# Graph layer: edge MLP, mean by source node, node MLP, residual, normalisation

A Trainium2 kernel in Tile, and a series of changes to it. Each change is traced through the code, then its result is given.

The fast path walks over blocks of 13 edge tiles in five epochs. For each block SP loads edge features and a 64-row window of node data, DVE turns destinations into one-hot columns and computes each edge's slot, PE and ACT form the hidden rows in `orows`, and Pool scatters them to DRAM row buffers by `rowidx`. Full steps of those buffers are read back and summed per node into `part`, and a node stage then finishes the output. The first `NEAR` groups get their window from `near`; later groups read destinations relative to their window from `relt` and projected node rows from `ytab`. `manual_schedule` keeps the listed engines in code order, tracked accesses and explicit edges supply the waits, and a flag selects `general_path` when the slot bounds fail.

## The inputs

The reference program's inputs, by name, type and shape:

~~~text
x: float32 [6250, 64]
src: int32 [206250]
dst: int32 [206250]
edge_attr_64: float32 [206250, 64]
L0_gnn_u: float32 [1, 16]
L0_gnn_W1a: float32 [128, 128]
L0_gnn_b1a: float32 [128]
L0_gnn_W1b: float32 [64, 128]
L0_gnn_b1b: float32 [64]
L0_gnn_W2a: float32 [128, 128]
L0_gnn_b2a: float32 [128]
L0_gnn_W2b: float32 [64, 128]
L0_gnn_b2b: float32 [64]
L0_gnn_Wr: float32 [64, 128]
L0_gnn_br: float32 [64]
~~~

## The kernel

This version passes the check below. Parts that the changes do not touch are left out, as marked.

~~~python
from contextlib import ExitStack
import concourse.bass as bass
import concourse.tile as tile
from concourse import mybir
from concourse._compat import with_exitstack
from concourse.masks import make_identity
F32 = mybir.dt.float32
BF16 = mybir.dt.bfloat16
I32 = mybir.dt.int32
U16 = mybir.dt.uint16
AF = mybir.ActivationFunctionType
ALU = mybir.AluOpType
PSUM = bass.MemoryType.PSUM
DRAM = bass.MemoryType.DRAM
P = 128
EPS = 1e-5
GRP = 52
SUB = 4
RUNS = 4
RED = 8
@with_exitstack
def general_path(
# ... lines 23 to 39 left out
):
    nc = tc.nc
    N, D = x.shape
    H = w1aT.shape[1]
    E = src.shape[0]
    NT = E // P
    NB = N // P + 1
    assert E % P == 0 and N % P != 0 and 2 * D == P and H == P
    NS = -(-(NT + NB) // (RUNS * RED)) * RUNS * RED
    RUN = NS // RUNS
    NPAD = NS - NT
    W = D + 2
    const = ctx.enter_context(tc.tile_pool(name="const", bufs=1))
    dram = ctx.enter_context(tc.tile_pool(name="dram", bufs=1, space=DRAM))
    rows = dram.tile([P * NS, W], F32, name="rows")
    sums = dram.tile([P * NS, D + 1], F32, name="sums")
    by_edge = ctx.enter_context(ExitStack())
    ep = by_edge.enter_context(tc.tile_pool(name="edge", bufs=1))
    src_i = ep.tile([P, NT], I32, name="src_i")
    nc.sync.dma_start(src_i, src.rearrange("(p t) -> p t", p=P))
    dst_i = ep.tile([P, NT], I32, name="dst_i")
    nc.scalar.dma_start(dst_i, dst.rearrange("(p t) -> p t", p=P))
    ident = const.tile([P, P], F32, name="ident")
    make_identity(nc, ident)
    iota_i = const.tile([P, P], I32, name="iota_i")
    nc.gpsimd.iota(iota_i, pattern=[[1, P]], base=0, channel_multiplier=0)
    iota = const.tile([P, P], F32, name="iota")
    nc.vector.tensor_copy(iota, iota_i)
    diff_i = const.tile([P, P], I32, name="diff_i")
    nc.gpsimd.iota(diff_i, pattern=[[1, P]], base=0, channel_multiplier=-1)
    before = const.tile([P, P], F32, name="before")
    nc.vector.tensor_scalar(before, diff_i, 0.0, None, op0=ALU.is_gt)
    ones = const.tile([P, P], F32, name="ones")
    nc.vector.memset(ones, 1.0)
    part_i = const.tile([P, 1], I32, name="part_i")
    nc.gpsimd.iota(part_i, pattern=[[0, 1]], base=0, channel_multiplier=NS)
    q = ep.tile([P, NPAD], F32, name="q")
    nc.gpsimd.iota(q, pattern=[[P, NPAD]], base=0, channel_multiplier=1, allow_small_or_imprecise_dtypes=True)
    t_f = ep.tile([P, NS], F32, name="t_f")
    nc.gpsimd.iota(t_f, pattern=[[1, NS]], base=0, channel_multiplier=0, allow_small_or_imprecise_dtypes=True)
    padrow = const.tile([P, W], F32, name="padrow")
    nc.vector.memset(padrow, 0.0)
    nc.vector.memset(padrow[:, D + 1 : D + 2], -1.0)
    eps = const.tile([P, 1], F32, name="eps")
    nc.vector.memset(eps, EPS)
    def load(ap, name):
        t = const.tile(list(ap.shape), F32, name=name)
        nc.scalar.dma_start(t, ap)
        return t
    def column(ap, name):
        t = const.tile([ap.shape[0], 1], F32, name=name)
        nc.scalar.dma_start(t, ap.rearrange("(p o) -> p o", o=1))
        return t
    def row(ap, name):
        t = const.tile([P, ap.shape[0]], F32, name=name)
        nc.scalar.dma_start(t, bass.AP(tensor=ap.tensor, offset=ap.offset, ap=[[0, P], [1, ap.shape[0]]]))
        return t
# ... lines 97 to 104 left out
    mp = by_edge.enter_context(tc.tile_pool(name="msg", bufs=ahead + 1))
    edge_v = edge.rearrange("(p t) f -> p t f", p=P)
    msgs = {}
    def loads(g):
        msg = mp.tile([P, GRP, 2 * D], F32, name="msg")
# ... lines 110 to 121 left out
    hi = ep.tile([P, NT], BF16, name="hi")
    aux = ep.tile([P, NT, 2], F32, name="aux")
    rowidx = ep.tile([P, NT], I32, name="rowidx")
    padidx = ep.tile([P, NPAD], I32, name="padidx")
    keep = const.tile([P, NS], F32, name="keep")
    lastidx = const.tile([P, NB], I32, name="lastidx")
    cross = const.tile([P, RUNS - 1, NB], F32, name="cross")
    running = [const.tile([P, NB], F32, name=f"running{i}") for i in range(2)]
    def to_rows(idx, slot_i, n, pool):
        a = pool.tile([P, n], I32, name="slot_lo")
        nc.vector.tensor_scalar(a, slot_i, P - 1, None, op0=ALU.bitwise_and)
        b = pool.tile([P, n], I32, name="slot_hi")
        nc.vector.tensor_scalar(b, slot_i, 7, None, op0=ALU.arith_shift_right)
        nc.vector.scalar_tensor_tensor(idx, a, float(NS), b, op0=ALU.mult, op1=ALU.add)
    with tc.tile_pool(name="sort", bufs=1) as sp, tc.tile_pool(name="sort_ps", bufs=1, space=PSUM) as spp:
        tmp_i = sp.tile([P, NT], I32, name="tmp_i")
        nc.vector.tensor_scalar(tmp_i, src_i, 7, None, op0=ALU.arith_shift_right)
        nc.vector.tensor_copy(hi, tmp_i)
        lo_i = sp.tile([P, NT], I32, name="lo_i")
# ... lines 141 to 143 left out
        cnt = sp.tile([P, NB], F32, name="cnt")
        mask0 = sp.tile([P, NT], BF16, name="mask0")
# ... lines 146 to 149 left out
        ps = spp.tile([P, 2, NB], F32, name="cnt_ps")
        nc.tensor.matmul(ps[:, 0, :], before, cnt, start=True, stop=True)
        nc.tensor.matmul(ps[:, 1, :], ones, cnt, start=True, stop=True)
        total = sp.tile([P, NB], F32, name="total")
        nc.vector.tensor_copy(total, ps[:, 1, :])
        tiles_i = sp.tile([P, NB], I32, name="tiles_i")
        nc.vector.tensor_scalar(tiles_i, total, 1.0, float(P - 1), op0=ALU.max, op1=ALU.add)
        tiles_s = sp.tile([P, NB], I32, name="tiles_s")
        nc.vector.tensor_scalar(tiles_s, tiles_i, 7, None, op0=ALU.arith_shift_right)
        tiles = sp.tile([P, NB], F32, name="tiles")
        nc.vector.tensor_copy(tiles, tiles_s)
        ends = sp.tile([P, NB], F32, name="ends")
        nc.vector.tensor_tensor_scan(ends, ones[:, :NB], tiles, 0.0, op0=ALU.mult, op1=ALU.add)
        starts = sp.tile([P, NB], F32, name="starts")
# ... lines 164 to 166 left out
        last = sp.tile([P, NB], F32, name="last")
        nc.vector.tensor_scalar(last, ends, -1.0, None, op0=ALU.add)
        part_f = sp.tile([P, 1], F32, name="part_f")
        nc.vector.tensor_copy(part_f, part_i)
        nc.vector.tensor_scalar(lastidx, last, part_f, None, op0=ALU.add)
        pads = sp.tile([P, NB], F32, name="pads")
        nc.vector.scalar_tensor_tensor(pads, tiles, float(P), total, op0=ALU.mult, op1=ALU.subtract)
        padend = sp.tile([P, NB], F32, name="padend")
        nc.vector.tensor_tensor_scan(padend, ones[:, :NB], pads, 0.0, op0=ALU.mult, op1=ALU.add)
        padstart = sp.tile([P, NB], F32, name="padstart")
        nc.vector.tensor_sub(padstart, padend, pads)
        pslot = sp.tile([P, NPAD], F32, name="pslot")
        nc.vector.tensor_copy(pslot, q)
        pedge = sp.tile([P, NPAD], F32, name="pedge")
# ... lines 181 to 185 left out
        pslot_i = sp.tile([P, NPAD], I32, name="pslot_i")
# ... lines 187 to 200 left out
    CH = min(8, ngrp)
    with (
        tc.tile_pool(name="slot", bufs=2) as slp,
        tc.tile_pool(name="slot1", bufs=1) as slp1,
        tc.tile_pool(name="orow", bufs=2) as op,
        tc.tile_pool(name="ew", bufs=3) as ew,
        tc.tile_pool(name="eps", bufs=2, space=PSUM) as eps_p,
    ):
        one16 = slp1.tile([P, CH * GRP], U16, name="one16")
        nc.vector.memset(one16, 1)
        state = {"i": 0}
        def slots(c0, c1):
            n = c1 - c0
            was, now = running[state["i"]], running[1 - state["i"]]
            state["i"] = 1 - state["i"]
            slot = slp1.tile([P, n], F32, name="slot", padded_shape=[P, CH * GRP])
            for b in range(NB):
                mask = slp.tile([P, n], U16, name="mask", padded_shape=[P, CH * GRP])
                nc.vector.tensor_scalar(mask, hi[:, c0:c1], float(b), None, op0=ALU.is_equal)
                scan = slp.tile([P, n], F32, name="scan", padded_shape=[P, CH * GRP])
                nc.vector.tensor_tensor_scan(
                    scan, one16[:, :n], mask, was[:, b : b + 1], op0=ALU.mult, op1=ALU.add
                )
                if b == 0:
                    nc.vector.tensor_copy(slot, scan)
                else:
                    nc.vector.copy_predicated(slot, mask, scan)
                if c1 < NT:
                    nc.scalar.copy(now[:, b : b + 1], scan[:, n - 1 : n])
            slot_i = slp1.tile([P, n], I32, name="slot_i", padded_shape=[P, CH * GRP])
            nc.vector.tensor_copy(slot_i, slot)
            to_rows(rowidx[:, c0:c1], slot_i, n, slp1)
        def scatter(idx, data):
            s = nc.gpsimd.indirect_dma_start(
                out=rows,
                out_offset=bass.IndirectOffsetOnAxis(ap=idx, axis=0),
                in_=data,
                in_offset=None,
            )
            tc.declare_no_dep(s.ins, group="slots", reason="each slot is written once")
            tc.add_to_no_dep_group("slots", s.ins)
        def edges(g):
            msg = msgs.pop(g)
            orow = op.tile([P, GRP, W], F32, name="orow")
            nc.scalar.copy(orow[:, :, D:], aux[:, g * GRP : (g + 1) * GRP, :])
            for k0 in range(0, GRP, SUB):
                tr = eps_p.tile([P, SUB * P], F32, name="tr")
                for j in range(SUB):
                    nc.tensor.transpose(tr[:, j * P : (j + 1) * P], msg[:, k0 + j, :], ident)
                mT = ew.tile([P, SUB * P], F32, name="mT")
                nc.vector.tensor_copy(mT, tr)
                p1 = eps_p.tile([P, SUB * P], F32, name="p1")
                nc.tensor.matmul(p1, w1a_t, mT, start=True, stop=True)
                h1 = ew.tile([P, SUB * P], F32, name="h1")
                nc.scalar.activation(h1, p1, AF.Relu, bias=b1a_t)
                p2 = eps_p.tile([P, SUB, D], F32, name="p2")
                for j in range(SUB):
                    nc.tensor.matmul(p2[:, j, :], h1[:, j * P : (j + 1) * P], w1b_t, start=True, stop=True)
                nc.vector.tensor_add(
                    orow[:, k0 : k0 + SUB, :D], p2, b1b_t[:, None, :].to_broadcast([P, SUB, D])
                )
            for k in range(GRP):
                t = g * GRP + k
                scatter(rowidx[:, t : t + 1], orow[:, k, :])
# ... lines 265 to 281 left out
    NF = N // P
    REM = N - NF * P
    np_ = ctx.enter_context(tc.tile_pool(name="node", bufs=1))
    zin = np_.tile([P, NB, 2 * D], F32, name="zin")
# ... lines 286 to 288 left out
    agg = np_.tile([P, NB, D + 1], F32, name="agg")
    ends_at = np_.tile([P, RUNS, D + 1], F32, name="ends_at")
    rows_v = rows.rearrange("(p r t) f -> p r t f", p=P, r=RUNS)
    sums_v = sums.rearrange("(p r t) f -> p r t f", p=P, r=RUNS)
    with (
        tc.tile_pool(name="rd", bufs=3) as rp,
        tc.tile_pool(name="rd_ps", bufs=6, space=PSUM) as rpp,
    ):
        was = None
        for t0 in range(0, RUN, RED):
            rt = rp.tile([P, RUNS, RED, W], F32, name="rt")
            nc.sync.dma_start(rt, rows_v[:, :, t0 : t0 + RED, :])
            oh = rp.tile([P, RUNS, RED, P], F32, name="oh")
# ... lines 302 to 307 left out
            acc = rp.tile([P, RUNS, RED, D + 1], F32, name="acc")
            for j in range(RED):
                ps = rpp.tile([P, RUNS, D + 1], F32, name="sum_ps")
# ... lines 311 to 324 left out
    with (
        tc.tile_pool(name="node1", bufs=1) as n1,
        tc.tile_pool(name="nw", bufs=3) as nw,
        tc.tile_pool(name="nw_ps", bufs=2, space=PSUM) as nps,
    ):
# ... lines 330 to 336 left out
        for r in range(RUNS - 1):
            part = n1.tile([P, NB, D + 1], F32, name="part")
# ... lines 339 to 345 left out
        xb = n1.tile([P, NB, D], F32, name="xb")
        nc.vector.tensor_add(xb, zin[:, :, :D], br_t[:, None, :].to_broadcast([P, NB, D]))
        rc = n1.tile([P, NB], F32, name="rc")
        y = n1.tile([P, NB, D], F32, name="y")
        mv = n1.tile([P, NB, 2], F32, name="mv")
        for b0 in range(0, NB, SUB):
# ... lines 352 to 358 left out
            tr = nps.tile([P, SUB * P], F32, name="ntr")
            for j in range(n):
                nc.tensor.transpose(tr[:, j * P : (j + 1) * P], zin[:, b0 + j, :], ident)
            zT = nw.tile([P, SUB * P], F32, name="zT")
            nc.vector.tensor_copy(zT[:, : n * P], tr[:, : n * P])
            p1 = nps.tile([P, SUB * P], F32, name="np1")
            nc.tensor.matmul(p1[:, : n * P], w2a_t, zT[:, : n * P], start=True, stop=True)
            z1 = nw.tile([P, SUB * P], F32, name="z1")
            nc.scalar.activation(z1[:, : n * P], p1[:, : n * P], AF.Relu, bias=b2a_t)
            p2 = nps.tile([D, SUB * P], F32, name="np2")
            nc.tensor.matmul(p2[:, : n * P], w2b_t, z1[:, : n * P], start=True, stop=True)
            z2 = nw.tile([D, SUB * P], F32, name="z2")
            nc.scalar.activation(z2[:, : n * P], p2[:, : n * P], AF.Identity, bias=b2b_t)
            p3 = nps.tile([P, SUB, D], F32, name="np3")
            for j in range(n):
                js = slice(j * P, (j + 1) * P)
                nc.tensor.matmul(p3[:, j, :], z2[:, js], wrz_t, start=True, stop=False)
                nc.tensor.matmul(p3[:, j, :], zT[:D, js], wrx_t, start=False, stop=True)
            nc.vector.tensor_add(y[:, bs, :], p3[:, :n, :], xb[:, bs, :])
            st = nw.tile([P, SUB, 6], F32, name="st")
# ... lines 379 to 381 left out
        rstd = n1.tile([P, NB], F32, name="rstd")
# ... lines 383 to 390 left out
NG = 13
WIN = 64
STEP = 77
EPOCHS = (82, 17, 14, 7, 4)
NEAR = 8
Y_AHEAD = 32
HEAD = 117
FULL = (4, 8, 12, 16, 18)
BIG = 2.0**20
LATE = 4
BUFS = 3
RD = 6
SUMS, TILES = 3, 14
SEG = 9
PRE = 6
ROWS, EDGES, READS = 5, 4, 9
SPREAD = 4.8
EARLY = 14
CLEAR = 4
FAR = -1000.0
def order_of(ngr):
    return [i * STEP % ngr for i in range(ngr)]
@with_exitstack
def fast_path(
# ... lines 415 to 435 left out
):
    nc = tc.nc
    D, N = xT.shape
    H = w1aT.shape[1]
    NT = srcT.shape[1]
    E = NT * P
    NB = N // P + 1
    NGR = NT // NG
    REM = N - (NB - 1) * P
    NE = len(EPOCHS)
    W = H + 2
    BLK = NG
    HALF = -(-NB // 2)
    T = BLK + 1
# ... lines 450 to 454 left out
        def __init__(self, epoch, at, lo, hi):
            self.epoch, self.at, self.lo, self.hi = epoch, at, lo, hi
    def by_bin(of_bin, of_rest):
        return [of_bin] * (NB - 1) + [of_rest]
    def edges_of(b, n):
        nodes = min(N, (b + 1) * P) - b * P
        mean = n * BLK * P * nodes * (1 / N - 1 / E)
        return nodes, mean, SPREAD * mean**0.5
    def low_of(b, n):
        _, mean, dev = edges_of(b, n)
        return max(0, int(mean - dev)) // P
# ... lines 466 to 471 left out
        def top_of(b):
            nodes, mean, dev = edges_of(b, n)
            own = [
                min((g + 1) * N / NGR, b * P + nodes) - max(g * N / NGR, b * P)
                for g in taken
            ]
            own = sum(v for v in own if v > 0)
            rest = E % N if b == NB - 1 and NGR - 1 in taken else 0
            return -(-int(mean + own + rest + dev + 2 * SPREAD) // P)
# ... lines 481 to 492 left out
    PADT = max(c - l for ep_ in epochs[:BUFS] for c, l in zip(ep_.cap, ep_.low))
    STRIDE = max(epochs[0].cap) * P
    for e, ep_ in enumerate(epochs[BUFS:]):
        assert all(a >= b for a, b in zip(epochs[e % BUFS].cap, ep_.cap))
    const = ctx.enter_context(tc.tile_pool(name="fconst", bufs=1))
    dram = ctx.enter_context(tc.tile_pool(name="fdram", bufs=1, space=DRAM))
    buffers = [dram.tile([NB * STRIDE, W], F32, name=f"rows{i}") for i in range(BUFS)]
    for e, ep_ in enumerate(epochs):
        ep_.rows = buffers[e % BUFS]
    relt = dram.tile([NGR, NG * P], BF16, name="relt")
    ytab = dram.tile([NB * P, H], F32, name="ytab")
    by_edge = ctx.enter_context(ExitStack())
    ep = by_edge.enter_context(tc.tile_pool(name="fedge", bufs=1))
    base_i = const.tile([1, NGR], I32, name="base_i")
    nc.sync.dma_start(base_i, first.rearrange("(o g) -> o g", o=1))
    rt_all = ep.tile([P, READS, RD * W], F32, name="rt")
    rts = [rt_all[:, i, :].rearrange("p (t f) -> p t f", f=W) for i in range(READS)]
    def lent(i, n):
        return rt_all.rearrange("p i f -> p (i f)")[:, i : i + n]
    src_i = lent(0, NT).bitcast(I32)
    nc.sync.dma_start(src_i[:, :HEAD], srcT[:, :HEAD])
    near_i = const.tile([P, NEAR], I32, name="near_i")
    nc.sync.dma_start(near_i[D:, :], first[:NEAR].rearrange("(o g) -> o g", o=1).to_broadcast([WIN, NEAR]))
    def load(ap, name):
        t = const.tile(list(ap.shape), F32, name=name)
        nc.sync.dma_start(t, ap)
        return t
    def column(ap, name):
        t = const.tile([ap.shape[0], 1], F32, name=name)
        nc.sync.dma_start(t, ap.rearrange("(p o) -> p o", o=1))
        return t
    w1x_t = const.tile([D + 1, H], F32, name="w1x_t")
    nc.scalar.dma_start(w1x_t[:D, :], w1aT[:D])
    nc.scalar.dma_start(w1x_t[D:, :], b1a.rearrange("(o p) -> o p", o=1))
    MV = 4
    mvs = const.tile([P, MV, H], F32, name="mv")
    nc.scalar.dma_start(mvs[:D], w1aT[D:, None, :].to_broadcast([D, MV, H]))
    mv = [mvs[:, i, :] for i in range(MV)]
    zT = const.tile([P, NB * P], F32, name="zT")
    near = lent(2 * NT + NG * P * 3 // 2, NEAR * WIN).rearrange("p (g w) -> p g w", w=WIN)
    nc.vector.memset(zT[:D, N:], 0.0)
    iota_i = const.tile([P, P], I32, name="iota_i")
    nc.gpsimd.iota(iota_i, pattern=[[1, P]], base=0, channel_multiplier=0)
    diff_i = const.tile([P, P], I32, name="diff_i")
    nc.gpsimd.iota(diff_i, pattern=[[1, P]], base=0, channel_multiplier=-1)
    eye_b = const.tile([P, P], F32, name="eye_b")
    nc.vector.tensor_scalar(eye_b, diff_i, 0.0, BIG, op0=ALU.is_equal, op1=ALU.mult)
    ones = const.tile([P, P], F32, name="ones")
    nc.vector.memset(ones, 1.0)
    part_i = const.tile([P, 1], I32, name="part_i")
    nc.gpsimd.iota(part_i, pattern=[[0, 1]], base=0, channel_multiplier=1)
    part_f = const.tile([P, 1], F32, name="part_f")
    nc.vector.tensor_copy(part_f, part_i)
    nc.gpsimd.memset(near[: D + 1], 1.0)
    for e, ep_ in enumerate(epochs):
        ep_.tot = const.tile([P, 2 * HALF], F32, name=f"tot{e}")
    win_i = const.tile([1, NGR], I32, name="win_i")
    nc.vector.tensor_scalar(win_i, base_i, float(N - WIN), None, op0=ALU.min)
    hi = ep.tile([P, NT], BF16, name="hi")
    lo = ep.tile([P, NT], BF16, name="lo")
    rowidx = ep.tile([P, NT], I32, name="rowidx")
    def bins(c0, c1):
        tmp_i = lent(NT, NT)[:, c0:c1].bitcast(I32)
        nc.vector.tensor_scalar(tmp_i, src_i[:, c0:c1], 7, None, op0=ALU.arith_shift_right)
        nc.vector.tensor_copy(hi[:, c0:c1], tmp_i)
        nc.vector.tensor_scalar(tmp_i, src_i[:, c0:c1], P - 1, None, op0=ALU.bitwise_and)
        nc.scalar.copy(lo[:, c0:c1], tmp_i)
    ident = const.tile([P, P], F32, name="ident")
    make_identity(nc, ident)
    padrow = const.tile([P, PADT * W], F32, name="padrow")
    nc.gpsimd.memset(padrow, 0.0)
    eps = const.tile([P, 1], F32, name="eps")
    nc.gpsimd.memset(eps, EPS)
    part = const.tile([P, NB, H + 1], F32, name="part")
    with (
        tc.tile_pool(name="orow", bufs=1) as op,
        tc.tile_pool(name="oh", bufs=3) as ohp,
        tc.tile_pool(name="node", bufs=4) as nodep,
        tc.tile_pool(name="cps", bufs=1, space=PSUM) as cpp,
        tc.tile_pool(name="slotp", bufs=1, space=PSUM) as slpp,
        tc.tile_pool(name="sps", bufs=2, space=PSUM) as spp,
        tc.tile_pool(name="hps", bufs=3, space=PSUM) as hp,
    ):
        by_slot = ctx.enter_context(ExitStack())
        rp = by_slot.enter_context(tc.tile_pool(name="rhs", bufs=1))
        slp = by_slot.enter_context(tc.tile_pool(name="slot", bufs=2))
        slp1 = by_slot.enter_context(tc.tile_pool(name="slot1", bufs=1))
        orows = [op.tile([P, BLK, W], F32, name=f"orow{i}") for i in range(ROWS)]
        for r in orows:
            nc.gpsimd.memset(r[:, :, H], 1.0)
        rhss = [rp.tile([P, NG * P], F32, name=f"rhs{i}") for i in range(EDGES)]
        def edges(g):
            nc.sync.dma_start(rhss[g % EDGES][:D, :], edgeT[:, g * NG * P : (g + 1) * NG * P])
        dst_i = lent(2 * NT, NG * P)[:NGR].bitcast(I32)
        rel = lent(2 * NT + NG * P, NG * P // 2)[:NGR].bitcast(BF16)
        out_of = const.tile([P, 2], F32, name="out_of")
        nc.vector.memset(out_of, 0.0)
        at_i = const.tile([NGR, 1], I32, name="at_i")
        at_f = const.tile([NGR, 1], F32, name="at_f")
        def load_x():
            half = NB // 2 * P
            nc.sync.dma_start(
                zT[D : D + 1, :].rearrange("o (b p) -> o b p", p=P), ones[:1, None, :].to_broadcast([1, NB, P])
            )
            nc.sync.dma_start(zT[:D, :half], xT[:, :half])
            nc.sync.dma_start(zT[:D, half:N], xT[:, half:])
        def load_dst():
            nc.sync.dma_start(at_i, first.rearrange("(g o) -> g o", o=1))
            nc.sync.dma_start(dst_i, dst.rearrange("(g e) -> g e", e=NG * P))
        def places_in_windows():
            nc.vector.tensor_scalar(at_f, at_i, float(N - WIN), None, op0=ALU.min)
            nc.vector.tensor_scalar(rel, dst_i, at_f, None, op0=ALU.subtract)
            nc.sync.dma_start(relt, rel)
        yv = ytab.rearrange("(b p) h -> p b h", p=P)
        def y_rows(b_lo, b_hi):
            for b0 in range(b_lo, b_hi, SUB):
                n = min(SUB, b_hi - b0)
                ps = hp.tile([P, SUB, H], F32, name="h_ps")
                for j in range(n):
                    b = b0 + j
                    nc.tensor.matmul(
                        ps[:, j, :], zT[: D + 1, b * P : (b + 1) * P], w1x_t, start=True, stop=True
                    )
                nc.scalar.copy(part[:, b0 : b0 + n, :H], ps[:, :n, :])
                if b0 + n == NB or (b0 + n) % (4 * SUB) == 0:
                    c0 = b0 // (4 * SUB) * (4 * SUB)
                    nc.scalar.dma_start(yv[:, c0 : b0 + n, :], part[:, c0 : b0 + n, :H])
        steady = cpp.tile([P, 512], F32, name="ramp")
# ... lines 621 to 628 left out
        one_w = const.tile([P, P], BF16, name="one_w")
        nc.vector.memset(one_w, 1.0)
        before_w = const.tile([P, P], BF16, name="before_w")
# ... lines 632 to 640 left out
        none_b = const.tile([P, 2 * HALF], BF16, name="none_b")
        nc.vector.memset(none_b, 0.0)
        NBAD = 5 + 5 * NE + 2 * len(FULL)
        bad = const.tile([P, NBAD], F32, name="bad")
        nc.vector.memset(bad, 0.0)
        early = const.tile([P, 2 * HALF], F32, name="early")
        places = {}
        def place(lo, hi_):
            if (lo, hi_) not in places:
                places[lo, hi_] = const.tile([P, hi_ - lo], F32, name=f"place{lo}_{hi_}")
                for t0, n in tiles_of(lo, hi_):
                    at = slp.tile([P, 1], F32, name="at")
# ... lines 653 to 657 left out
        def unused(ep_):
            st = ep_.steps[-1]
            for i, (b0, b1) in enumerate(((0, NB - 1), (NB - 1, NB))):
                n, c = b1 - b0, st.hi[b0] - st.lo[b0]
                m = const.tile([P, n * c], BF16, name=f"unused{epochs.index(ep_)}_{i}")
# ... lines 663 to 669 left out
        def wrong(tot, tiles, sign, pool):
            for b0, b1 in ((0, NB - 1), (NB - 1, NB)):
                if tiles[b0] > 0:
                    over = pool.tile([P, NB], F32, name="over")
# ... lines 674 to 678 left out
        def tiles_of(lo, hi_):
            t0 = lo
            while t0 < hi_:
                n = -(-(hi_ - t0) // -(-(hi_ - t0) // RD))
                yield t0, n
                t0 += n
        hads = {}
        def bins_of(k):
            ep_ = epoch_of[k]
            c0 = k * BLK
            oh = slp.tile([P, 2 * HALF * T], BF16, name="bins")
            had = slp.tile([P, 2 * HALF * T], BF16, name="had")
            by_bin = oh.rearrange("p (b t) -> p b t", t=T)
            was = none_b if k == ep_.first else state["had"][:, :, BLK]
            nc.vector.tensor_tensor(by_bin[:, :, 0], was, on.rearrange("p (b t) -> p b t", t=T)[:, :, 1], op=ALU.mult)
            nc.vector.tensor_tensor(
                by_bin[:, :, 1:],
                ramp[:, : 2 * HALF, None].to_broadcast([P, 2 * HALF, BLK]),
                hi[:, None, c0 : c0 + BLK].to_broadcast([P, 2 * HALF, BLK]),
                op=ALU.is_equal,
            )
            nc.vector.tensor_tensor_scan(had, on, oh, 0.0, op0=ALU.mult, op1=ALU.add)
            oh, had = (v.rearrange("p (b t) -> p b t", t=T) for v in (oh, had))
            state["had"] = hads[k] = had
            return oh, had
        def counts_of(oh, had):
            ps = slpp.tile([P, 2, 512], F32, name="cnt_ps")
            for i in range(2):
                v = ps[:, i, : HALF * T].rearrange("p (b t) -> p b t", t=T)
                b = slice(i * HALF, (i + 1) * HALF)
                nc.tensor.matmul(v, one_w, had[:, b, :], start=True, stop=False)
                nc.tensor.matmul(v[:, :, :BLK], before_w, oh[:, b, 1:], start=False, stop=True)
            return ps
        def slots(k, ps):
            ep_ = epoch_of[k]
            c0 = k * BLK
            at = (k - ep_.first) % SEG * BLK
            if at == 0:
                m = min(ep_.end - k, SEG) * BLK
                state["bin"] = slp1.tile([P, SEG * BLK], F32, name="bin_at")[:, :m]
                nc.vector.tensor_scalar(
                    state["bin"], hi[:, c0 : c0 + m], float(STRIDE), -BIG, op0=ALU.mult, op1=ALU.add
                )
            v = ps[:, :, : HALF * T].rearrange("p i (b t) -> p i b t", t=T)
            row = slp.tile([P, T], F32, name="row")
            nc.vector.tensor_reduce(row, v.rearrange("p i b t -> p t i b"), axis=mybir.AxisListType.XY, op=ALU.max)
            def by_now(t):
                nc.vector.tensor_copy(t.rearrange("p (i b) -> p i b", i=2), v[:, :, :, BLK])
            s = nc.vector.scalar_tensor_tensor(
                rowidx[:, c0 : c0 + BLK], row[:, :BLK], BIG + STRIDE - 1,
                state["bin"][:, at : at + BLK], op0=ALU.min, op1=ALU.add,
            )
            state["slots"] = s.ins
            if k + 1 == EARLY:
                by_now(early)
                wrong(early, epochs[0].low, ALU.is_gt, slp)
            for st in ep_.steps[:-1]:
                if k + 1 == st.at:
                    full = slp1.tile([P, 2 * HALF], F32, name="full")
                    by_now(full)
                    wrong(full, st.hi, ALU.is_lt, slp)
            if k + 1 == ep_.end:
                by_now(ep_.tot)
                unused(ep_)
                if (ep_.end - ep_.first) * BLK > 255:
                    most = slp.tile([P, 2 * HALF], F32, name="most")
                    nc.vector.tensor_scalar(
                        most, hads[k][:, :, BLK], 255.5, None, op0=ALU.is_gt, op1=ALU.add,
                        accum_out=bad[:, state["bad"] :][:, :1],
                    )
                    state["bad"] += 1
        def group(g):
            rhs = rhss[g % EDGES]
            if g < NEAR:
                all_of = dst[g * NG * P : (g + 1) * NG * P].rearrange("(o e) -> o e", o=1)
                s = nc.sync.dma_start(rhs[D:, :].bitcast(I32), all_of.to_broadcast([WIN, NG * P]))
                edges(g)
                with tc.issue_after(s.ins):
                    w = nc.sync.value_load(win_i[0:1, g : g + 1], min_val=0, max_val=N - WIN)
                nc.sync.dma_start(near[:D, g, :], xT[:, bass.ds(w, WIN)])
                return rhs, None, mv[g % MV]
            edges(g)
            half = NG * P // 2
            rel = rhs[D:, :].bitcast(BF16).rearrange("p (h e) -> p h e", h=2)[:, :, half:]
            s = nc.sync.dma_start(
                rel, relt[g : g + 1, :].rearrange("o (h e) -> o h e", h=2).to_broadcast([WIN, 2, half])
            )
            with tc.issue_after(s.ins):
                w = nc.sync.value_load(win_i[0:1, g : g + 1], min_val=0, max_val=N - WIN)
            m = mv[g % MV]
            nc.sync.dma_start(m[D:, :], ytab[bass.ds(w, WIN), :])
            return rhs, rel, m
        def columns(g):
            rhs, rel, _ = made[g]
            if g < NEAR:
                nc.vector.tensor_tensor(
                    rhs[D:, :], rhs[D:, :].bitcast(I32), near_f[D:, g : g + 1].to_broadcast([WIN, NG * P]),
                    op=ALU.is_equal,
                )
                return
            nc.vector.tensor_tensor(
                rhs[D:, :].rearrange("p (h e) -> p h e", h=2), rel,
                in_win[D:, :, None].to_broadcast([WIN, 2, NG * P // 2]), op=ALU.is_equal,
            )
        def window(g):
            ps = hp.tile([P, H], F32, name="h_ps")
            nc.tensor.matmul(ps[D:, :], near[: D + 1, g, :], w1x_t, start=True, stop=True)
            nc.scalar.copy(mv[g % MV][D:, :], ps[D:, :])
        made = {}
        def hidden(k, parts):
            orow = orows[k % ROWS]
            rhs, _, m = made[k]
            for k0, n in parts:
                ps = hp.tile([P, SUB, H], F32, name="h_ps")
                for j in range(n):
                    c = k0 + j
                    nc.tensor.matmul(ps[:, j, :], rhs[:, c * P : (c + 1) * P], m, start=True, stop=True)
                nc.scalar.activation(orow[:, k0 : k0 + n, :H], ps[:, :n, :], AF.Relu)
        def scatter(ep_, k):
            e, orow = epochs.index(ep_), orows[k % ROWS]
            for j in range(BLK):
                t = k * BLK + j
                s = nc.gpsimd.indirect_dma_start(
                    out=ep_.rows,
                    out_offset=bass.IndirectOffsetOnAxis(ap=rowidx[:, t : t + 1], axis=0),
                    in_=orow[:, j, :],
                    in_offset=None,
                )
                tc.declare_no_dep(s.ins, group=f"slots{e}", reason="each slot is written once")
                tc.add_to_no_dep_group(f"slots{e}", s.ins)
                tc.add_to_no_dep_group(f"block{k}", s.ins)
                scattered[t] = s.ins.name
                for i, st in enumerate(ep_.steps[:-1]):
                    if st.at <= k:
                        tc.declare_no_dep(s.ins, group=f"reads{i}", reason="later edges have later slots")
                if k < EARLY:
                    tc.declare_no_dep(s.ins, group="cleared", reason="no edge has these slots yet")
                if k == EARLY and j == 0:
                    for c in cleared:
                        tc.add_manual_dep(
                            s.ins, c.name,
                            mybir.DependencyInfo(mybir.DependencyClass.Sync, mybir.DependencyReason.DATA),
                            reason="edges may have these slots",
                        )
        cleared, scattered = [], {}
        def clear(e, i):
            ep_ = epochs[e]
            v = ep_.rows.rearrange("(b s) f -> b s f", b=NB)
            step = (NB - 1) // CLEAR
            parts = [(i * step, (i + 1) * step)] + [(NB - 1, NB)] * (i == CLEAR - 1)
            for b0, b1 in parts:
                c, l = ep_.cap[b0], ep_.low[b0]
                if c == l:
                    continue
                s = nc.scalar.dma_start(
                    v[b0:b1, l * P : c * P, :].rearrange("b (p r) f -> p b (r f)", p=P),
                    padrow[:, None, : (c - l) * W].to_broadcast([P, b1 - b0, (c - l) * W]),
                )
                if e == 0:
                    tc.declare_no_dep(s.ins, group="slots0", reason="no edge has these slots yet")
                    tc.add_to_no_dep_group("cleared", s.ins)
                    cleared.append(s.ins)
        def read(k, st, b0, nb, t0, n):
            rt = rts[state["rt"] % READS][:, : nb * n, :]
            state["rt"] += 1
            v = st.epoch.rows.rearrange("(b s) f -> b s f", b=NB)[b0 : b0 + nb, t0 * P : (t0 + n) * P, :]
# ... lines 845 to 851 left out
            for t in range((st.at - 1) * BLK, st.at * BLK):
                tc.add_manual_dep(
# ... lines 854 to 858 left out
        def nodes_of(st, reads):
            ep_ = st.epoch
            res, at_tile = ohp.tile([P, TILES, P], F32, name="oh"), 0
            for b0, nb, t0, n, rt in reads:
                node = rt[:, :, H + 1]
                if st is ep_.steps[-1] and t0 + n > ep_.low[b0]:
                    rest = int(b0 == NB - 1)
                    at = (0 if rest else b0 * (st.hi[b0] - st.lo[b0])) + t0 - st.lo[b0]
                    node = nodep.tile([P, RD], F32, name="node")[:, : nb * n]
# ... lines 868 to 899 left out
        def groups_of(st):
            res, bins_, tiles = [], 0, 0
            for b, nb, t0, n in reads_of(st):
# ... lines 903 to 908 left out
                res[-1].append((b, nb, t0, n))
            return res
        class Sums:
            def __init__(self, k, st, reads):
                self.st, self.reads = st, [(*r, read(k, st, *r)) for r in reads]
                self.b0 = reads[0][0]
                self.nb = reads[-1][0] + reads[-1][1] - self.b0
        issued, marked, totals = [], [], []
        def mark():
            if issued:
                g = issued.pop(0)
                g.oh = nodes_of(g.st, g.reads)
                marked.append(g)
        def collect(n):
            while len(totals) > n:
                g = totals.pop(0)
                to = part[:, g.b0 : g.b0 + g.nb, :]
                if g.st is steps[0]:
                    nc.scalar.copy(to, g.ps[:, : g.nb, :])
                else:
                    nc.vector.tensor_add(to, to, g.ps[:, : g.nb, :])
        def sum_next():
            if not marked:
                mark()
            g = marked.pop(0)
            g.ps = spp.tile([P, SUMS, H + 1], F32, name="sum_ps")
            summed(g.st, g.reads, g.oh, lambda b: g.ps[:, b - g.b0, :])
            totals.append(g)
            mark()
            collect(1)
            return g
        epoch_of = [ep_ for ep_ in epochs for _ in range(ep_.end - ep_.first)]
        groups_at = [[] for _ in range(NGR + LATE)]
        for st, after in zip(steps, steps[1:]):
            grs = groups_of(st)
            n = after.at - st.at
            for i in range(n):
                groups_at[st.at + LATE + i] = [(st, g) for g in grs[i * len(grs) // n : (i + 1) * len(grs) // n]]
        to_issue = []
        def issue(k):
            while to_issue and sum(len(g.reads) for g in issued + marked) + len(to_issue[0][1]) <= READS:
                issued.append(Sums(k, *to_issue.pop(0)))
        clears = {5 + 2 * i: (0, i) for i in range(CLEAR)}
        for e in range(1, BUFS):
            clears.update({8 * e + 2 + 2 * i: (e, i) for i in range(CLEAR)})
        assert max(clears) < EPOCHS[0] and 5 + 2 * CLEAR <= EARLY
        nq = zT
        xr = const.tile([P, NB, D], F32, name="xr")
        def nodes_ahead(b0):
            n = min(SUB, NB - b0)
            cols = slice(b0 * P, (b0 + n) * P)
            qp = hp.tile([P, SUB * P], F32, name="h_ps")
            nc.tensor.matmul(qp[:, : n * P], w2x_t, zT[: D + 1, cols], start=True, stop=True)
            xp = hp.tile([P, 2, SUB, D], F32, name="h_ps")
# ... lines 963 to 972 left out
        in_order.enter_context(
            tc.manual_schedule(
                engines={
                    mybir.EngineType.PE, mybir.EngineType.Activation, mybir.EngineType.DVE, mybir.EngineType.SP
# ... lines 977 to 979 left out
        for g in range(3):
            made[g] = group(g)
        window(0)
        counts = counts_of(*bins_of(0))
        columns(0)
        slots(0, counts)
        for k, ep_ in enumerate(epoch_of):
            if k + 3 < NGR:
                made[k + 3] = group(k + 3)
            due = len(issued) + len(marked) + len(to_issue)
            to_issue += groups_at[k]
            nc.scalar.copy(orows[k % ROWS][:, :, H + 1], lo[:, k * BLK : (k + 1) * BLK])
            if k == 0:
                hidden(k, ((0, 4), (4, 3), (7, 3), (10, 3)))
                window(1)
                columns(1)
                ahead = bins_of(1)
            if k + 1 < NGR:
                counts = counts_of(*ahead)
            if k > 0:
                hidden(k, ((0, 4), (4, 3), (7, 3)))
            if k + 2 < NEAR:
                window(k + 2)
            if k == NEAR - 6:
                load_x()
                load_dst()
            if k + 2 < NGR:
                columns(k + 2)
                ahead = bins_of(k + 2)
            if k == NEAR - 5:
                nc.sync.dma_start(src_i[:, HEAD:], srcT[:, HEAD:])
            if k == NEAR - 2:
                bins(HEAD, NT)
                for i, o in enumerate((ALU.min, ALU.max)):
                    nc.vector.tensor_reduce(out_of[:NGR, i : i + 1], rel, axis=mybir.AxisListType.X, op=o)
            if k == 1:
                wn1b, wn2b = load(w1b, "wn1b"), load(w2b, "wn2b")
                b1b_c, b2b_c = column(b1b, "b1b_c"), column(b2b, "b2b_c")
                w2x_t = const.tile([D + 1, H], F32, name="w2x_t")
# ... lines 1019 to 1022 left out
                wrx_t = const.tile([D + 1, D], F32, name="wrx_t")
                nc.sync.dma_start(wrx_t[:D, :], wrT[D:])
                nc.sync.dma_start(wrx_t[D:, :], br.rearrange("(o p) -> o p", o=1))
            if k == 4:
                wps = hp.tile([P, P], F32, name="h_ps")
                nc.tensor.matmul(wps, wn1b, w2m_t, start=True, stop=True)
                wam_t = const.tile([P, P], F32, name="wam_t")
                nc.vector.tensor_copy(wam_t, wps)
                wps = hp.tile([P, D], F32, name="h_ps")
                nc.tensor.matmul(wps, wn2b, wrz_t, start=True, stop=True)
                wzz_t = const.tile([P, D], F32, name="wzz_t")
                nc.vector.tensor_copy(wzz_t, wps)
                nwzz_t = const.tile([P, D], F32, name="nwzz_t")
                nc.vector.tensor_scalar(nwzz_t, wps, -1.0, None, op0=ALU.mult)
                wps = hp.tile([P, H + D], F32, name="h_ps")
# ... lines 1038 to 1047 left out
            for i in range(max(due, 1)):
                if due > 0:
                    sum_next()
                    issue(k)
                if i == 0 and k + 1 < NGR:
                    slots(k + 1, counts)
                if i == min(1, max(due, 1) - 1):
                    if k > 0:
                        hidden(k, ((10, 3),))
                    made.pop(k)
                    scatter(ep_, k)
            if due == 0:
                collect(0)
            if k == NEAR - 5:
                y_rows(0, Y_AHEAD)
            if k == NEAR - 4:
                y_rows(Y_AHEAD, NB)
                places_in_windows()
        for k in range(NGR, NGR + LATE):
            to_issue += groups_at[k]
            issue(k)
            while issued or marked:
# ... lines 1070 to 1072 left out
        NF = N // P
        by_slot.close()
        with tc.tile_pool(name="nw", bufs=3) as nw:
            class Nodes:
                def __init__(self, g):
                    self.b0, self.nb = g.b0, g.nb
                    self.bins = slice(g.b0, g.b0 + g.nb)
                    self.cols = slice(g.b0 * P, (g.b0 + g.nb) * P)
                def means(self):
                    rc = nw.tile([P, SUMS], F32, name="rc")[:, : self.nb]
                    nc.vector.tensor_scalar(rc, part[:, self.bins, H], 1.0, None, op0=ALU.max)
                    nc.vector.reciprocal(rc, rc)
                    self.agg = nw.tile([P, SUMS, H], F32, name="agg")
# ... lines 1086 to 1089 left out
                def turned(self):
                    tr = hp.tile([P, SUMS * P], F32, name="h_ps")
                    for j in range(self.nb):
                        nc.tensor.transpose(tr[:, j * P : (j + 1) * P], self.agg[:, j, :], ident)
                    self.aT = nw.tile([P, SUMS * P], F32, name="aT")[:, : self.nb * P]
                    nc.scalar.copy(self.aT, tr[:, : self.nb * P])
                def layer(self):
                    p1 = hp.tile([P, SUMS * P], F32, name="h_ps")[:, : self.nb * P]
                    nc.tensor.matmul(p1, wam_t, self.aT, start=True, stop=True)
                    nc.vector.tensor_max(nq[:, self.cols], nq[:, self.cols], p1)
                def residual(self):
                    p3 = hp.tile([P, SUMS, D], F32, name="h_ps")
# ... lines 1102 to 1104 left out
                    y = self.y = nw.tile([P, SUMS, D], F32, name="y")
                    nc.vector.tensor_add(y[:, : self.nb, :], p3[:, : self.nb, :], xr[:, self.bins, :])
                    st = nw.tile([P, SUMS, 6], F32, name="st")
                    self.mvr = nw.tile([P, SUMS, 2], F32, name="mvr")
# ... lines 1109 to 1112 left out
                def written(self):
                    n, y, mvr, b0 = self.nb, self.y, self.mvr, self.b0
                    rstd = nw.tile([P, SUMS], F32, name="rstd")
                    nc.scalar.activation(rstd[:, :n], mvr[:, :n, 1], AF.Sqrt, bias=eps)
                    nc.vector.reciprocal(rstd[:, :n], rstd[:, :n])
                    off = nw.tile([P, SUMS], F32, name="off")
# ... lines 1119 to 1150 left out
            past = nw.tile([P, 1], F32, name="past")
            nc.vector.tensor_scalar(past, part_f, float(REM), None, op0=ALU.is_ge)
            cnt_all = nw.tile([P, NB], F32, name="cnt_all")
            nc.vector.tensor_copy(cnt_all, part[:, :, H])
            nc.vector.tensor_add(cnt_all[:, NB - 1 :], cnt_all[:, NB - 1 :], past)
            none = nw.tile([P, NB], F32, name="none")
# ... lines 1157 to 1160 left out
            bad_ps = slpp.tile([P, NBAD], F32, name="cnt_ps")
            nc.tensor.matmul(bad_ps, ones, bad, start=True, stop=True)
            sum_bad = nw.tile([P, 1], F32, name="sum_bad")
            nc.vector.tensor_reduce(sum_bad, bad_ps, axis=mybir.AxisListType.X, op=ALU.add)
            nc.vector.tensor_scalar(flag, sum_bad, 1.0e6, None, op0=ALU.min)
    by_edge.close()
_WEIGHTS = ["W1a", "b1a", "W1b", "b1b", "W2a", "b2a", "W2b", "b2b", "Wr", "br"]
def kernel(**inputs):
    import numpy as np
    import concourse.bacc as bacc
    from concourse.bass_utils import run_bass_kernel_spmd
    x, src, dst, edge = (np.asarray(inputs[k]) for k in ("x", "src", "dst", "edge_attr_64"))
    n, e = x.shape[0], src.shape[0]
    rest = -e % (P * GRP)
    src = np.pad(src, (0, rest), constant_values=n)
    dst = np.pad(dst, (0, rest), constant_values=n - 1)
    edge = np.pad(edge, ((0, rest), (0, 0)))
    of = (np.asarray(order_of(src.size // (P * NG)))[:, None] * (P * NG) + np.arange(P * NG)).reshape(-1)
    src_o, dst_o, edge_o = src[of], dst[of], edge[of]
# ... lines 1180 to 1195 left out
    nc = bacc.Bacc("TRN2", target_bir_lowering=False, num_devices=1)
    ap = {
        k: nc.dram_tensor(k, a.shape, mybir.dt.from_np(a.dtype), kind="ExternalInput").ap()
# ... lines 1199 to 1201 left out
    out = nc.dram_tensor("out_dram", x.shape, F32, kind="ExternalOutput").ap()
    weights = [ap[k] for k in _WEIGHTS]
    with tile.TileContext(nc) as tc:
        with tc.tile_pool(name="flag", bufs=1) as fp:
            flag = fp.tile([P, 1], I32, name="flag")
            fast_path(
                tc, flag, *[ap[k] for k in ("xT", "srcT", "dst_o", "first", "edgeT", "w1b", "w2b")], *weights, out
            )
            odd = nc.values_load(flag[0:1, 0:1], min_val=0, max_val=1000000)
            with tc.If(odd > 0):
                general_path(tc, *[ap[k] for k in ("x", "src", "dst", "edge")], *weights, out)
    return run_bass_kernel_spmd(nc, [arrays], core_ids=[0]).results[0]["out_dram"]
~~~

## The check

Each version is built for the chip and then run in the instruction-level simulator with its race detector on. The run must end, and the outputs must be finite and agree with the reference within bounds. A version can fail by a data race (a PSUM bank conflict among them), a semaphore race, a deadlock, NaN or inf, wrong values, a read of memory that it has not written, or a refusal by the build. The simulator fills memory that was never written with NaN and refuses most reads of bytes that still belong to an earlier tile. Tile gives a tile its slot at its first write; tiles of one tag take their slots in the order in which the code first writes them, while other ready work may be reordered; a deadlock over slots is found when the kernel is built.

## Change 1, to the kernel above

~~~diff
--- before.py
+++ after.py
@@ -407,6 +407,8 @@
 SPREAD = 4.8
 EARLY = 14
 CLEAR = 4
+REST = 336
+AT = (5, 12)
 FAR = -1000.0
 def order_of(ngr):
     return [i * STEP % ngr for i in range(ngr)]
@@ -577,6 +579,7 @@
         rp = by_slot.enter_context(tc.tile_pool(name="rhs", bufs=1))
         slp = by_slot.enter_context(tc.tile_pool(name="slot", bufs=2))
         slp1 = by_slot.enter_context(tc.tile_pool(name="slot1", bufs=1))
+        rest = const.tile([P, REST], F32, name="rest")
         orows = [op.tile([P, BLK, W], F32, name=f"orow{i}") for i in range(ROWS)]
         for r in orows:
             nc.gpsimd.memset(r[:, :, H], 1.0)
@@ -753,8 +756,7 @@
                 all_of = dst[g * NG * P : (g + 1) * NG * P].rearrange("(o e) -> o e", o=1)
                 s = nc.sync.dma_start(rhs[D:, :].bitcast(I32), all_of.to_broadcast([WIN, NG * P]))
                 edges(g)
-                with tc.issue_after(s.ins):
-                    w = nc.sync.value_load(win_i[0:1, g : g + 1], min_val=0, max_val=N - WIN)
+                w = nc.sync.value_load(win_i[0:1, g : g + 1], min_val=0, max_val=N - WIN)
                 nc.sync.dma_start(near[:D, g, :], xT[:, bass.ds(w, WIN)])
                 return rhs, None, mv[g % MV]
             edges(g)
@@ -763,8 +765,7 @@
             s = nc.sync.dma_start(
                 rel, relt[g : g + 1, :].rearrange("o (h e) -> o h e", h=2).to_broadcast([WIN, 2, half])
             )
-            with tc.issue_after(s.ins):
-                w = nc.sync.value_load(win_i[0:1, g : g + 1], min_val=0, max_val=N - WIN)
+            w = nc.sync.value_load(win_i[0:1, g : g + 1], min_val=0, max_val=N - WIN)
             m = mv[g % MV]
             nc.sync.dma_start(m[D:, :], ytab[bass.ds(w, WIN), :])
             return rhs, rel, m
@@ -806,6 +807,8 @@
                 )
                 tc.declare_no_dep(s.ins, group=f"slots{e}", reason="each slot is written once")
                 tc.add_to_no_dep_group(f"slots{e}", s.ins)
+                for _ in range(3 if j in AT else 1):
+                    nc.gpsimd.memset(rest if j in AT else rest[:, :1], 0.0)
                 tc.add_to_no_dep_group(f"block{k}", s.ins)
                 scattered[t] = s.ins.name
                 for i, st in enumerate(ep_.steps[:-1]):
@@ -973,7 +976,8 @@
         in_order.enter_context(
             tc.manual_schedule(
                 engines={
-                    mybir.EngineType.PE, mybir.EngineType.Activation, mybir.EngineType.DVE, mybir.EngineType.SP
+                    mybir.EngineType.PE, mybir.EngineType.Activation, mybir.EngineType.DVE, mybir.EngineType.SP,
+                    mybir.EngineType.Pool,
                 }
             )
         )
~~~

The change adds Pool to the engines of `manual_schedule`, follows each scatter DMA with `gpsimd.memset` calls on a new `rest` tile, and drops `issue_after` around both `value_load` calls. Two things are to be checked: whether every Pool instruction, taken in code order, waits only on work that can finish without later Pool instructions, and whether each `value_load` still supplies the right `w` to its window DMA.

The printed Pool work in the block loop is `scatter`: 13 `indirect_dma_start` calls per block, one memset of `rest[:, :1]` after eleven of them and three of the whole `rest` after `j` 5 and 12. A scatter of block `k` reads `rowidx`, written by `slots(k, ...)` one iteration earlier or ahead of the loop, and `orows[k % ROWS]`, whose last writer `hidden` stands above `scatter(ep_, k)`. Block 14 also waits for `cleared`, filled at `k` 5, 7, 9 and 11. `rest` is one tile that nothing reads, so its memsets wait for no other engine. ACT refills a row buffer five blocks later and then waits for an earlier scatter. Every wait points backwards in the code, so no circle closes.

`win_i` is written once, by DVE, ahead of the schedule. SP was already among the engines, so it takes `s`, the `value_load` and the window DMA in code order. `issue_after` added only an order behind `s.ins` and carried no data. `w` comes from column `g` and is used by the next SP instruction, so each window DMA has its own start.

Verdict: it passes the check.

Result: the version passed the check.

## Change 2, on top of change 1

~~~diff
--- before.py
+++ after.py
@@ -392,7 +392,7 @@
 WIN = 64
 STEP = 77
 EPOCHS = (82, 17, 14, 7, 4)
-NEAR = 8
+NEAR = 9
 Y_AHEAD = 32
 HEAD = 117
 FULL = (4, 8, 12, 16, 18)
@@ -403,7 +403,7 @@
 SUMS, TILES = 3, 14
 SEG = 9
 PRE = 6
-ROWS, EDGES, READS = 5, 4, 9
+ROWS, EDGES, READS = 5, 5, 9
 SPREAD = 4.8
 EARLY = 14
 CLEAR = 4
@@ -526,7 +526,7 @@
     w1x_t = const.tile([D + 1, H], F32, name="w1x_t")
     nc.scalar.dma_start(w1x_t[:D, :], w1aT[:D])
     nc.scalar.dma_start(w1x_t[D:, :], b1a.rearrange("(o p) -> o p", o=1))
-    MV = 4
+    MV = EDGES
     mvs = const.tile([P, MV, H], F32, name="mv")
     nc.scalar.dma_start(mvs[:D], w1aT[D:, None, :].to_broadcast([D, MV, H]))
     mv = [mvs[:, i, :] for i in range(MV)]
@@ -981,15 +981,13 @@
                 }
             )
         )
-        for g in range(3):
+        for g in range(EDGES - 1):
             made[g] = group(g)
         window(0)
         counts = counts_of(*bins_of(0))
         columns(0)
         slots(0, counts)
         for k, ep_ in enumerate(epoch_of):
-            if k + 3 < NGR:
-                made[k + 3] = group(k + 3)
             due = len(issued) + len(marked) + len(to_issue)
             to_issue += groups_at[k]
             nc.scalar.copy(orows[k % ROWS][:, :, H + 1], lo[:, k * BLK : (k + 1) * BLK])
@@ -1004,15 +1002,15 @@
                 hidden(k, ((0, 4), (4, 3), (7, 3)))
             if k + 2 < NEAR:
                 window(k + 2)
-            if k == NEAR - 6:
+            if k == NEAR - EDGES - 2:
                 load_x()
                 load_dst()
             if k + 2 < NGR:
                 columns(k + 2)
                 ahead = bins_of(k + 2)
-            if k == NEAR - 5:
+            if k == NEAR - EDGES - 1:
                 nc.sync.dma_start(src_i[:, HEAD:], srcT[:, HEAD:])
-            if k == NEAR - 2:
+            if k == NEAR - EDGES + 2:
                 bins(HEAD, NT)
                 for i, o in enumerate((ALU.min, ALU.max)):
                     nc.vector.tensor_reduce(out_of[:NGR, i : i + 1], rel, axis=mybir.AxisListType.X, op=o)
@@ -1049,6 +1047,8 @@
             if k in clears:
                 clear(*clears[k])
             issue(k)
+            if k + EDGES - 1 < NGR:
+                made[k + EDGES - 1] = group(k + EDGES - 1)
             for i in range(max(due, 1)):
                 if due > 0:
                     sum_next()
@@ -1062,9 +1062,9 @@
                     scatter(ep_, k)
             if due == 0:
                 collect(0)
-            if k == NEAR - 5:
+            if k == NEAR - EDGES - 1:
                 y_rows(0, Y_AHEAD)
-            if k == NEAR - 4:
+            if k == NEAR - EDGES:
                 y_rows(Y_AHEAD, NB)
                 places_in_windows()
         for k in range(NGR, NGR + LATE):
@@ -1197,7 +1197,7 @@
     for k in _WEIGHTS:
         arrays[k] = np.asarray(inputs["L0_gnn_" + k]).T
     arrays = {f"in_{k}": np.ascontiguousarray(a) for k, a in arrays.items()}
-    nc = bacc.Bacc("TRN2", target_bir_lowering=False, num_devices=1)
+    nc = bacc.Bacc("TRN2", target_bir_lowering=False, num_devices=1, dynamic_dma_scratch_size=8192)
     ap = {
         k: nc.dram_tensor(k, a.shape, mybir.dt.from_np(a.dtype), kind="ExternalInput").ap()
         for k, a in arrays.items()
~~~

The change raises `EDGES` and `MV` to 5 and `NEAR` to 9, issues `group` four blocks ahead after `issue(k)`, ties setup steps to `EDGES`, and sets the DMA scratch to 8192. Two things are to be checked: whether `group(k + EDGES - 1)` refills `rhss` and `mv` entries only after their last reader, and whether `relt`, `ytab` and `hi` are written before their first reads.

`group(k + EDGES - 1)` is `group(k + 4)` and fills entry `(k + 4) % 5`, which is `(k - 1) % 5`, in `rhss` and, from group 9 on, in `mv`. The last reader of that entry is `hidden` of block `k - 1`: its `((10, 3),)` part, or all four parts for block 0, is in iteration `k - 1`. The refill follows in iteration `k`, so the tracked dependency makes it wait for those matmuls. For earlier groups `window(k + 2)` fills the `mv` entry, which `hidden` of block `k - 3` read last. `columns(k + 2)` uses a group made two iterations earlier, or one of the four made ahead of the loop.

With `NEAR` 9 and `EDGES` 5, `load_x` and `load_dst` run at `k` 2, `y_rows(0, Y_AHEAD)` at 3, and `y_rows(Y_AHEAD, NB)` with `places_in_windows` at the end of 4. `group(8)`, also at 4, takes the `near` branch. The first read of `relt` and `ytab` is `group(9)` at 5, behind both writers.

The second part of `src_i` is loaded at 3 and `bins(HEAD, NT)` runs at 6. `bins_of(8)` at 6 ends at column 116; `bins_of(9)` starts at 117, which is `HEAD`, at 7. All three are written in time.

Verdict: it passes the check.

Result: the version passed the check.

## Change 3, on top of change 1

~~~diff
--- before.py
+++ after.py
@@ -409,6 +409,7 @@
 CLEAR = 4
 REST = 336
 AT = (5, 12)
+AHEAD, FREE, EACH = 2, 30, 42
 FAR = -1000.0
 def order_of(ngr):
     return [i * STEP % ngr for i in range(ngr)]
@@ -807,7 +808,7 @@
                 )
                 tc.declare_no_dep(s.ins, group=f"slots{e}", reason="each slot is written once")
                 tc.add_to_no_dep_group(f"slots{e}", s.ins)
-                for _ in range(3 if j in AT else 1):
+                for _ in range(rests[k] if j in AT else 1):
                     nc.gpsimd.memset(rest if j in AT else rest[:, :1], 0.0)
                 tc.add_to_no_dep_group(f"block{k}", s.ins)
                 scattered[t] = s.ins.name
@@ -948,6 +949,10 @@
             for i in range(n):
                 groups_at[st.at + LATE + i] = [(st, g) for g in grs[i * len(grs) // n : (i + 1) * len(grs) // n]]
         to_issue = []
+        def rest_of(k):
+            tiles = sum(nb * n for _, g in groups_at[min(k + AHEAD, NGR - 1)] for _, nb, _, n in g)
+            return max(2, round((4 * (BLK + tiles) - FREE) / EACH))
+        rests = [rest_of(k) for k in range(NGR)]
         def issue(k):
             while to_issue and sum(len(g.reads) for g in issued + marked) + len(to_issue[0][1]) <= READS:
                 issued.append(Sums(k, *to_issue.pop(0)))
~~~

The change replaces the fixed three memsets of `rest` at the `AT` positions with a count per block, `rests[k]`, computed from the tiles in `groups_at` two blocks ahead. Two things are to be checked: whether `rest_of` indexes and unpacks a fully built `groups_at` before `scatter` first uses `rests`, and whether the scatters' ordering against reads and clears holds for any number of memsets.

`groups_at` has `NGR + LATE` lists, and the loop over `zip(steps, steps[1:])` that fills them stands directly above `to_issue = []`. `rest_of` comes after it, so the lists are complete. Its index is `min(k + AHEAD, NGR - 1)`, within range. Each entry is a pair `(st, g)`, and `g` holds tuples appended as `(b, nb, t0, n)`, which `_, nb, _, n` unpacks. With no tiles the formula is (4 * 13 - 30) / 42, rounded to 1 and raised to 2, so every count is an integer of at least 2. `scatter` looks `rests` up when called, inside the block loop, after the list was assigned.

The memsets write only `rest`, which no instruction reads. The calls on the groups `slots`, `block`, `reads` and `cleared` all take `s.ins`, the scatter DMA, and `scattered[t]` stores that DMA's name. At `k == EARLY` the first scatter carries a Sync edge to each clear. The pairs left unordered are justified by disjoint slots, which do not depend on time. More memsets therefore delay a scatter without removing an edge or adding a wait on another engine, and the order holds for any count.

Verdict: it passes the check.

Result: the version passed the check.

## Change 4, on top of change 2

~~~diff
--- before.py
+++ after.py
@@ -392,7 +392,7 @@
 WIN = 64
 STEP = 77
 EPOCHS = (82, 17, 14, 7, 4)
-NEAR = 9
+NEAR = 8
 Y_AHEAD = 32
 HEAD = 117
 FULL = (4, 8, 12, 16, 18)
@@ -1002,15 +1002,15 @@
                 hidden(k, ((0, 4), (4, 3), (7, 3)))
             if k + 2 < NEAR:
                 window(k + 2)
-            if k == NEAR - EDGES - 2:
+            if k == NEAR - 6:
                 load_x()
                 load_dst()
             if k + 2 < NGR:
                 columns(k + 2)
                 ahead = bins_of(k + 2)
-            if k == NEAR - EDGES - 1:
+            if k == NEAR - 5:
                 nc.sync.dma_start(src_i[:, HEAD:], srcT[:, HEAD:])
-            if k == NEAR - EDGES + 2:
+            if k == NEAR - 2:
                 bins(HEAD, NT)
                 for i, o in enumerate((ALU.min, ALU.max)):
                     nc.vector.tensor_reduce(out_of[:NGR, i : i + 1], rel, axis=mybir.AxisListType.X, op=o)
~~~

The change returns `NEAR` to 8 with `EDGES` at 5, and fixes the iterations of `load_x`, `load_dst`, the second `src_i` load and `bins(HEAD, NT)` relative to `NEAR` alone. Two things are to be checked: whether `y_rows` and `places_in_windows` follow their loads and precede `group(8)`, and whether `bins(HEAD, NT)` fills `hi` before `bins_of` reads past column `HEAD`.

`load_x` and `load_dst` run at `k == NEAR - 6`, which is 2, in the middle of the iteration. `y_rows(0, Y_AHEAD)` has `NEAR - EDGES - 1`, also 2, but stands at the end of that iteration, so its matmuls see `zT` already written in code order and wait for the loads. `y_rows(Y_AHEAD, NB)` and `places_in_windows` run at the end of 3. The two calls meet at bin 32, a multiple of the 16 bins that one store covers, so every row of `ytab` is stored. `group(8)`, the first with `g < NEAR` false, is issued at `k` 4 by `group(k + EDGES - 1)`. Its reads of `relt` and `ytab` come after all their writes and wait for them: the Trainium skill, "DMA: Bandwidth & Descriptors", makes the completion semaphore the order between two DMAs, and both tables are tracked tiles.

`src_i[:, HEAD:]` is loaded at 3, and `bins(HEAD, NT)` runs at `NEAR - 2`, which is 6. `bins_of(8)`, earlier in iteration 6, reads columns 104 to 116. `bins_of(9)` at 7 starts at 117, equal to `HEAD`. The columns are filled one iteration before use.

Verdict: it passes the check.

Result: the version passed the check.

## Change 5, on top of change 3

~~~diff
--- before.py
+++ after.py
@@ -403,7 +403,7 @@
 SUMS, TILES = 3, 14
 SEG = 9
 PRE = 6
-ROWS, EDGES, READS = 5, 4, 9
+ROWS, EDGES, READS = 5, 5, 9
 SPREAD = 4.8
 EARLY = 14
 CLEAR = 4
@@ -527,7 +527,7 @@
     w1x_t = const.tile([D + 1, H], F32, name="w1x_t")
     nc.scalar.dma_start(w1x_t[:D, :], w1aT[:D])
     nc.scalar.dma_start(w1x_t[D:, :], b1a.rearrange("(o p) -> o p", o=1))
-    MV = 4
+    MV = EDGES
     mvs = const.tile([P, MV, H], F32, name="mv")
     nc.scalar.dma_start(mvs[:D], w1aT[D:, None, :].to_broadcast([D, MV, H]))
     mv = [mvs[:, i, :] for i in range(MV)]
@@ -986,15 +986,13 @@
                 }
             )
         )
-        for g in range(3):
+        for g in range(EDGES - 1):
             made[g] = group(g)
         window(0)
         counts = counts_of(*bins_of(0))
         columns(0)
         slots(0, counts)
         for k, ep_ in enumerate(epoch_of):
-            if k + 3 < NGR:
-                made[k + 3] = group(k + 3)
             due = len(issued) + len(marked) + len(to_issue)
             to_issue += groups_at[k]
             nc.scalar.copy(orows[k % ROWS][:, :, H + 1], lo[:, k * BLK : (k + 1) * BLK])
@@ -1054,6 +1052,8 @@
             if k in clears:
                 clear(*clears[k])
             issue(k)
+            if k + EDGES - 1 < NGR:
+                made[k + EDGES - 1] = group(k + EDGES - 1)
             for i in range(max(due, 1)):
                 if due > 0:
                     sum_next()
@@ -1202,7 +1202,7 @@
     for k in _WEIGHTS:
         arrays[k] = np.asarray(inputs["L0_gnn_" + k]).T
     arrays = {f"in_{k}": np.ascontiguousarray(a) for k, a in arrays.items()}
-    nc = bacc.Bacc("TRN2", target_bir_lowering=False, num_devices=1)
+    nc = bacc.Bacc("TRN2", target_bir_lowering=False, num_devices=1, dynamic_dma_scratch_size=8192)
     ap = {
         k: nc.dram_tensor(k, a.shape, mybir.dt.from_np(a.dtype), kind="ExternalInput").ap()
         for k, a in arrays.items()
~~~

The change raises `EDGES` and `MV` to 5, issues `group` four blocks ahead after `issue(k)`, and sets the DMA scratch to 8192, keeping `NEAR` and its setup conditions. Two things are to be checked: whether each `rhss` and `mv` entry is refilled only after `hidden` has finished with it, and whether `relt` and `ytab` are written before the first `group` call that reads them.

`group(k + 4)` fills entry `(k - 1) % 5` of `rhss` and, from group 8 on, of `mv`. The last reader is `hidden` of block `k - 1`, complete in the code of iteration `k - 1`, so the refill in iteration `k` waits for it. This place holds.

`relt` has one writer, `nc.sync.dma_start(relt, rel)` in `places_in_windows`, called under `k == NEAR - 4`. With `NEAR` 8 that is the end of iteration 4. In the same iteration, straight after `issue(k)`, the new line calls `group(8)`. Because `8 < NEAR` is false, it takes the second branch and broadcasts `relt[g : g + 1, :]` to 64 partitions.

SP follows code order, so this read stands ahead of the write. When the read is recorded there is no earlier write to wait for; it is the write that must wait for the read. The DMA therefore fetches a row of `relt` that holds nothing but unwritten DRAM, which is NaN throughout.

A second risk lies in the same call: `ytab` rows from 4096 on are stored only by `y_rows(Y_AHEAD, NB)` at the end of iteration 4, and a window may reach them. That read follows the `relt` DMA on SP, so `relt` is met first.

Verdict: it produces NaN or inf.

Result: the version produced NaN or inf.

~~~text
NonfiniteError: relt_67 has 106496 nan elements, 100%
~~~

## Change 6, on top of change 2

~~~diff
--- before.py
+++ after.py
@@ -403,7 +403,7 @@
 SUMS, TILES = 3, 14
 SEG = 9
 PRE = 6
-ROWS, EDGES, READS = 5, 5, 9
+ROWS, EDGES, READS = 5, 4, 9
 SPREAD = 4.8
 EARLY = 14
 CLEAR = 4
@@ -526,7 +526,7 @@
     w1x_t = const.tile([D + 1, H], F32, name="w1x_t")
     nc.scalar.dma_start(w1x_t[:D, :], w1aT[:D])
     nc.scalar.dma_start(w1x_t[D:, :], b1a.rearrange("(o p) -> o p", o=1))
-    MV = EDGES
+    MV = 4
     mvs = const.tile([P, MV, H], F32, name="mv")
     nc.scalar.dma_start(mvs[:D], w1aT[D:, None, :].to_broadcast([D, MV, H]))
     mv = [mvs[:, i, :] for i in range(MV)]
~~~

The change returns `EDGES` and `MV` to 4 while `NEAR` stays 9, so the prefetch distance and the setup iterations written with `EDGES` shift. Two things are to be checked: whether `bins(HEAD, NT)` writes the `hi` columns from `HEAD` on before `bins_of` first reads them, and whether `relt` and `ytab` are complete before `group(9)` reads them.

`bins(HEAD, NT)` now runs at `k == NEAR - EDGES + 2`, which is 9 - 4 + 2 = 7. `HEAD` is 117, or nine blocks of 13, so the first block that needs columns from `HEAD` on is block 9. `bins_of(k + 2)` reaches block 9 at `k` 7 too, with `c0` equal to 117.

Within iteration 7 the line `ahead = bins_of(k + 2)` stands above the `bins(HEAD, NT)` branch. Both work on DVE, which `manual_schedule` keeps in code order. The `is_equal` over `hi[:, None, c0 : c0 + BLK]` therefore reads columns 117 to 129 while `bins` has yet to write them. No earlier write exists for it to wait on, so the read meets unwritten bytes of `hi`. On a chip the comparison would use whatever bytes lie there, and the slots could be wrong.

The other place holds. `load_x` and `load_dst` run at 3, `y_rows(0, Y_AHEAD)` at 4, and `y_rows(Y_AHEAD, NB)` with `places_in_windows` at the end of 5. `group(k + 3)` reaches 9 at `k` 6, after `relt` and `ytab` were written. The fault is in `hi` alone.

Verdict: it reads memory that it has not written, or goes out of bounds.

Result: the version read memory that it had not written, or went out of bounds.

~~~text
RuntimeError: Attempt to read data for sbuf tensor hi_105 (id: 25) accessed memory that's uninitialized
~~~
